# A change to a kernel

A Trainium2 kernel in raw Bass. Each change is traced through the code before it is run; then its result is given, and at the end why.

## The inputs

The reference program's inputs, by name, type and shape:

~~~text
x: float32 [8, 512, 512]
ctx_1024: float32 [8, 120, 512]
L0_xattn_Wk: float32 [512, 512]
L0_xattn_Wv: float32 [512, 512]
L0_xattn_bv: float32 [512]
L0_xattn_Wq: float32 [512, 512]
L0_xattn_bq: float32 [512]
L0_xattn_Wo: float32 [512, 512]
L0_xattn_bo: float32 [512]
L0_ffn_Wg: float32 [512, 8]
L0_ffn_bg: float32 [8]
L0_ffn_W1: float32 [8, 512, 512]
L0_ffn_b1: float32 [8, 512]
L0_ffn_W2: float32 [8, 512, 512]
L0_ffn_b2: float32 [8, 512]
~~~

## The kernel

This version passes the check below. Parts that the changes do not touch are left out, as marked.

~~~python
import concourse.bass as bass
from concourse import mybir
from contextlib import ExitStack
F32 = mybir.dt.float32
BF16 = mybir.dt.bfloat16
I32 = mybir.dt.int32
ALU = mybir.AluOpType
ACT = mybir.ActivationFunctionType
AX = mybir.AxisListType
P = 128
D = 512
C = D // P
B = 8
S = 512
K = 120
E = 8
T = B * S
EPS = 1e-5
SCALE = float(D) ** -0.5
NT = T // P
U = 8
G = 4
NTURN = NT // U
ROW = D + 4
SPAN = P + T
DUMMY = E * SPAN
NJ = (T + E * (P - 1)) // P
R = 3
NJTURN = NJ // R
OOB = T + 1
def need(eng, sem, value):
    if not (isinstance(value, int) and value <= 0):
        eng.wait_ge(sem, value)
def wait_apart(eng, sem, value, waits):
    if isinstance(value, int):
        return need(eng, sem, value)
    eng.wait_ge(sem, value)
    eng.sem_inc(waits, 1)
class Count:
    def __init__(self, sem, base=0):
        self.sem, self.base, self.n = sem, base, 0
    def inc(self, ins):
        self.n += 1
        return ins.then_inc(self.sem, 1)
    @property
    def value(self):
        return self.base + self.n
def is_tile(t):
    return not isinstance(t, int) or 0 <= t < NT
def build(nc, x, ctx_in, Wk, Wv, bv, Wq, bq, Wo, bo, Wg, bg, W1, b1, W2, b2, out):
    x_rows = x.rearrange("b s d -> (b s) d")
    out_rows = out.rearrange("b s d -> (b s) d")
    routed = nc.dram_tensor("routed_rows", (E * SPAN + P, ROW), F32, kind="Internal").ap()
    ctx = ExitStack()
    with ctx:
        def sb(name, shape, dt=F32):
            return ctx.enter_context(nc.sbuf_tensor(name, shape, dt))
        def sem(name):
            return ctx.enter_context(nc.semaphore(name))
# ... lines 60 to 63 left out
        work = sb("work", [P, U * ROW + 4 * D])
        key_bias = sb("key_bias", [1, B * P])
        val_gate = sb("value_gate_columns", [K, B * E])
        ident = sb("identity", [P, P])
        ones_f = sb("ones_f32", [P, P])
        ones_h = sb("ones_bf16", [P, P], BF16)
        before = sb("strictly_before", [P, P], BF16)
        wg_sb = sb("gate_weights", [P, C, E])
        bg_bc = sb("gate_bias", [P, E])
        gate_sum = sb("gate_weight_sums", [P, E])
        vg_bias = sb("value_gate_bias", [P, E])
        slot_base = sb("slot_base", [P, E])
        first_pick = sb("first_pick_rank", [P, E])
        half = sb("minus_half", [P, NT])
        brow12 = sb("bias_rows", [3 * C, P])
# ... lines 79 to 86 left out
        ve2 = sb("var_eps_x1", [P, U])
        rstd1 = sb("rstd_x", [P, NT])
        std1 = sb("std_x", [P, NT])
        negm1 = sb("neg_mean_x", [P, NT])
# ... lines 91 to 93 left out
        rinv = sb("row_sum_inverses", [P, U])
        za = sb("gate_from_x", [P, U, E])
        z = sb("gate_logits", [P, U, E])
        dm = sb("mean_difference", [P, G])
        zt = sb("gate_scratch", [P, G, E])
        zm = sb("gate_max", [P, G])
        pick = sb("expert_one_hot", [P, G, E], BF16)
        seen = sb("picks_seen", [P, G + 1, E], BF16)
        slot_f = sb("slot_float", [P, G])
        slot_i = sb("slot_index", [P, U], I32)
        cnt = sb("expert_counts", [P, E])
        ti = sb("tiles_int", [P, E], I32)
# ... lines 106 to 112 left out
        rows = work[:, 0:U * ROW].rearrange("p (u r) -> p u r", u=U)
# ... lines 114 to 122 left out
        wv_sb, wo_sb = (w_of[:, 6, m, :].rearrange("p (c n) -> p c n", c=C) for m in range(2))
# ... lines 124 to 126 left out
        bo_cb = w_of[:, 3, 0, D:2 * D].rearrange("p (c t) -> p c t", c=C)
# ... lines 128 to 131 left out
        def carve(n):
            at[0] += n
            return work[:, at[0] - n:at[0]]
# ... lines 135 to 141 left out
        bank = [ctx.enter_context(nc.psum_tensor(f"bank{n}", [P, D], F32)) for n in range(8)]
        ld = {n: sem(f"loaded_{n}") for n in ("wk", "wq", "ctx", "wv", "wo", "wg", "bias", "bo", "bg")}
# ... lines 144 to 146 left out
        consts = sem("constants_ready")
        pool_seq = sem("pool_sequence")
        dve_seq = sem("vector_sequence")
        pool_waits = sem("pool_waits_passed")
        dve_waits = sem("vector_waits_passed")
        pre_mm = sem("preparation_products")
        pre_act = sem("preparation_copies_act")
        pre_dve = sem("preparation_copies_dve")
# ... lines 155 to 166 left out
        pv_done = sem("values_mixed")
        x1_done = sem("x1_done")
        stats2 = sem("stats_of_x1")
        scal2 = sem("scales_of_x1")
        picked = sem("experts_picked")
        ranked = sem("ranks_done")
        slotted = sem("slots_ready")
        sent = [sem(f"rows_routed_{g}") for g in range(2)]
        counted = sem("experts_counted")
        tabled = sem("tile_table_ready")
        row_in = [sem(f"row_tile_loaded_{r}") for r in range(R)]
        xn2_ready = sem("xn2_ready")
# ... lines 179 to 187 left out
        out_done = sem("output_tile_ready")
        out_sent = [sem(f"output_sent_{r}") for r in range(R)]
        NCONST = 11
        jobs = (["dve"] + ["act"] * (C + 1 + B + C + C + 2 + 2 * C + 2) + ["dve"] * (3 + 2 * B))
        J_BIAS = 0
        J_KQ = 1
        J_U = J_KQ + C
        J_CTX = J_U + 1
        J_WOT = J_CTX + B
        J_OV = J_WOT + C
        J_WOG = J_OV + C
        J_WVG = J_WOG + 1
        J_KEYS = J_WVG + 1
        J_KB = J_KEYS + 2 * C
        J_VB = J_KB + 2
        J_VGB = J_VB + 1
        J_GSUM = J_VGB + 1
        J_VAL = J_GSUM + 1
        NJOBS = J_VAL + 2 * B
        assert NJOBS == len(jobs)
        def copied(eng, n):
            same = sum(1 for who in jobs[:n + 1] if who == jobs[n])
            eng.wait_ge(pre_act if jobs[n] == "act" else pre_dve, same)
        block = ctx.enter_context(nc.Block())
        @block.sync
        def _(sp):
            def chunked(w):
                return w.rearrange("(c p) n -> p c n", p=P)
            def load_expert(e):
                sp.dma_start(w_of[:, e, 0, :].rearrange("p (c n) -> p c n", c=C), chunked(W1[e])).then_inc(w_in, 16)
                sp.dma_start(w_of[:, e, 1, :].rearrange("p (c n) -> p c n", c=C), chunked(W2[e])).then_inc(w_in, 16)
# ... lines 219 to 232 left out
            def load_x(t, u):
                need(sp, x1_done, 2 * t - 2 * U + 2)
                sp.dma_start(xs[:, u, :], x_rows[bass.ds(t * P, P), :]).then_inc(x_in[u], 16)
# ... lines 236 to 263 left out
        def _(pool):
            seq = Count(pool_seq)
            def link(ins):
                seq.inc(ins)
                pool.wait_ge(pool_seq, seq.value)
            pool.sem_inc(res_ready, R)
            nc.gpsimd.memset(ones_f[:, :], 1.0).then_inc(consts, 1)
            nc.gpsimd.memset(ones_h[:, :], 1.0).then_inc(consts, 1)
            nc.gpsimd.memset(half[:, :], -0.5).then_inc(consts, 1)
            nc.gpsimd.memset(key_bias[:, :], 0.0).then_inc(consts, 1)
            nc.gpsimd.memset(seen[:, 0, :], 0.0).then_inc(consts, 1)
            link(nc.gpsimd.memset(ident[:, :], 0.0))
            nc.gpsimd.affine_select(out=ident[:, :], in_=ident[:, :], compare_op=ALU.not_equal, fill=1.0, base=0,
                                    pattern=[[-1, P]], channel_multiplier=1).then_inc(consts, 1)
            link(nc.gpsimd.memset(before[:, :], 1.0))
            nc.gpsimd.affine_select(out=before[:, :], in_=before[:, :], compare_op=ALU.is_gt, fill=0.0, base=0,
                                    pattern=[[1, P]], channel_multiplier=-1).then_inc(consts, 1)
            nc.gpsimd.iota(slot_base[:, :], pattern=[[SPAN, E]], base=P, channel_multiplier=0,
                           allow_small_or_imprecise_dtypes=True).then_inc(consts, 1)
            nc.gpsimd.iota(first_pick[:, :], pattern=[[-1, E]], base=E, channel_multiplier=0,
                           allow_small_or_imprecise_dtypes=True).then_inc(consts, 1)
            nc.gpsimd.iota(jota[:, :], pattern=[[1, NJ]], base=0, channel_multiplier=0,
                           allow_small_or_imprecise_dtypes=True).then_inc(consts, 1)
            nc.gpsimd.iota(eota[:, :], pattern=[[1, E]], base=0, channel_multiplier=0,
                           allow_small_or_imprecise_dtypes=True).then_inc(consts, 1)
# ... lines 289 to 300 left out
            nc.gpsimd.tensor_tensor(nmr1[:, :], negm1[:, :], rstd1[:, :], ALU.mult).then_inc(scal1, 1)
            nc.gpsimd.tensor_tensor(std1[:, :], ve1[:, :], rstd1[:, :], ALU.mult).then_inc(scal1, 1)
            def scale(c, n, g):
                gs = slice(G * g, G * (g + 1))
                wait_apart(pool, stats2, n + 1, pool_waits)
                c.inc(nc.gpsimd.tensor_scalar(ve2[:, gs], mv2[:, gs, 1], EPS, 1.0, ALU.add, ALU.mult))
                c.inc(nc.gpsimd.tensor_scalar(rows[:, gs, D], mv2[:, gs, 0], -1.0, 0.0, ALU.mult, ALU.add))
                wait_apart(pool, pool_seq, c.value, pool_waits)
                nc.gpsimd.tensor_tensor(rows[:, gs, D + 1], ve2[:, gs], half[:, 0:G], ALU.pow).then_inc(scal2, 1)
            def route(n, g):
                wait_apart(pool, slotted, n + 1, pool_waits)
                for j in range(G * g, G * (g + 1)):
                    pool.indirect_dma_start(routed, bass.IndirectOffsetOnAxis(ap=slot_i[:, j:j + 1], axis=0),
                                            rows[:, j, :], None).then_inc(sent[g], 16)
            def renumber(c, i, g):
                gs = slice(G * g, G * (g + 1))
                wait_apart(pool, sent[g], i * 16 * G + 16 * G, pool_waits)
                c.inc(nc.gpsimd.tensor_scalar(ids[:, gs], ids[:, gs], float(P * U), 1.0, ALU.add, ALU.mult))
                wait_apart(pool, pool_seq, c.value, pool_waits)
            per_turn = 2 * 3
            start = seq.value
            with pool.Fori(0, NTURN) as i:
                c = Count(pool_seq, start + i * per_turn)
# ... lines 324 to 329 left out
            def normalise(j, r, turn):
                wait_apart(pool, row_in[r], 16 * turn + 16, pool_waits)
                wait_apart(pool, tx2_done, j, pool_waits)
                nc.gpsimd.tensor_scalar(xn2, rrow[r][:, 0:D], rrow[r][:, D:D + 1], rrow[r][:, D + 1:D + 2],
                                        ALU.add, ALU.mult).then_inc(xn2_ready, 1)
                wait_apart(pool, out_sent[r], 16 * turn, pool_waits)
                ex = pool.value_load(table[0:1, 2, bass.ds(j, 1)], min_val=0, max_val=(E - 1) * D)
                nc.gpsimd.tensor_copy(out_id[:, r:r + 1], rrow[r][:, D + 2:D + 3].bitcast(I32))
                nc.gpsimd.tensor_tensor(res[r], rrow[r][:, 0:D], vals[:, bass.ds(ex, D)],
                                        ALU.add).then_inc(res_ready, 1)
            def send(j, r):
                wait_apart(pool, out_done, j + 1, pool_waits)
                pool.indirect_dma_start(out_rows, bass.IndirectOffsetOnAxis(ap=out_id[:, r:r + 1], axis=0),
                                        res[r], None, bounds_check=T - 1, oob_is_err=False).then_inc(out_sent[r], 16)
# ... lines 344 to 357 left out
        def _(act):
# ... lines 359 to 365 left out
            def copy(n, dst, src, scale=1.0):
                assert jobs[n] == "act"
                act.wait_ge(pre_mm, n + 1)
                nc.scalar.activation(dst, src, ACT.Copy, scale=scale).then_inc(pre_act, 1)
# ... lines 370 to 395 left out
            def normalise(t, j, turn):
                act.wait_ge(x_in[j], turn * 16 + 16)
                need(act, tx_done, t - 1)
                nc.scalar.activation(xn[j % 2], xs[:, j, :], ACT.Identity, bias=nmr1[:, bass.ds(t, 1)],
                                     scale=rstd1[:, bass.ds(t, 1)]).then_inc(xn_ready, 1)
            def xT(t, j):
                act.wait_ge(tx_done, t + 1)
                need(act, s_done, t)
                nc.scalar.activation(xnT, bank[0][:, :].rearrange("p (c t) -> p c t", c=C),
                                     ACT.Copy).then_inc(xT_done, 1)
            def exp(t, j):
                act.wait_ge(s_read, 2 * t + 2)
                need(act, pt_done, t - 1)
                nc.scalar.activation(prob[j % 2], bank[2 + j % 2][:, 0:K], ACT.Exp, bias=negmax[:, j:j + 1],
                                     accum_out=rowsum[:, j:j + 1]).then_inc(exp_done, 1)
            def pT(t, j):
                act.wait_ge(pt_done, t + 1)
                need(act, pv_done, t - 1)
                nc.scalar.activation(probT[j % 2], bank[4 + j % 2][0:K, 0:P], ACT.Copy).then_inc(pT_done, 1)
            def step(k, j, turn):
                if is_tile(k):
                    normalise(k, j, turn)
                    xT(k, j)
                if is_tile(k - 1):
                    exp(k - 1, (j - 1) % U)
                if is_tile(k - 2):
                    pT(k - 2, (j - 2) % U)
            act.wait_ge(scal1, 2)
            act.wait_ge(pre_mm, NJOBS)
            for k in range(U):
                step(k, k, 0)
            with act.Fori(1, NTURN) as i:
                for j in range(U):
                    step(i * U + j, j, i)
            for k in range(NT, NT + 3):
                step(k, k % U, NTURN)
            act.wait_ge(tabled, 1)
            act.wait_ge(sent[1], 16 * G * NTURN)
            def x2T_copy(j):
                act.wait_ge(tx2_done, j + 1)
                act.wait_ge(h_done, j)
                nc.scalar.activation(x2T, bank[0][:, :].rearrange("p (c t) -> p c t", c=C),
                                     ACT.Copy).then_inc(x2T_done, 1)
            def gelu(j):
                act.wait_ge(hb_done, j + 1)
                act.wait_ge(tg_done, j)
                nc.scalar.activation(gel, hid, ACT.Gelu).then_inc(g_done, 1)
            def gT_copy(j):
                act.wait_ge(tg_done, j + 1)
                act.wait_ge(y_done, j)
                nc.scalar.activation(gelT, bank[2][:, :].rearrange("p (c t) -> p c t", c=C),
                                     ACT.Copy).then_inc(gT_done, 1)
# ... lines 448 to 458 left out
        def _(dve):
            seq = Count(dve_seq)
            def link(ins):
                seq.inc(ins)
                dve.wait_ge(dve_seq, seq.value)
            def ready(n):
                assert jobs[n] == "dve"
                dve.wait_ge(pre_mm, n + 1)
            n = J_BIAS
            ready(n)
            nc.vector.tensor_copy(bcol[:, :], bank[n % 8][:, 0:3 * C]).then_inc(pre_dve, 1)
            dve.wait_ge(pre_dve, 1)
            link(nc.vector.tensor_copy(bv_bc, bcol[:, C:2 * C].unsqueeze(2).to_broadcast([P, C, P])))
            link(nc.vector.tensor_copy(bo_cb, bcol[:, 2 * C:3 * C].unsqueeze(2).to_broadcast([P, C, P])))
            for n in range(NT // G):
                dve.wait_ge(xg_in[n % 2], 16 * (n // 2 + 1))
                for u in range(G):
                    seq.inc(nc.vector.bn_stats(stats[:, u, :], xs[:, G * (n % 2) + u, :]))
                dve.wait_ge(dve_seq, seq.value)
                for u in range(G):
                    nc.vector.bn_aggr(mv1[:, G * n + u, :], stats[:, u, :]).then_inc(stats1, 1)
                dve.wait_ge(stats1, G * (n + 1))
            dve.wait_ge(ld["wg"], 16)
            keys4 = keys[:, :].rearrange("p (b c k) -> p b c k", b=B, c=C)
            for c in range(C):
                link(nc.vector.tensor_copy(keys4[:, :, c, K:P], wg_sb[:, c:c + 1, :].to_broadcast([P, B, E])))
            n = J_VB
            ready(n)
            dve.wait_ge(ld["bo"], 16)
            nc.vector.tensor_tensor(val_bias, bank[n % 8][:, :], bo_bc, ALU.add).then_inc(pre_dve, 1)
            for n, dst in ((J_VGB, vg_bias), (J_GSUM, gate_sum)):
                ready(n)
                nc.vector.tensor_copy(dst[:, :], bank[n % 8][:, 0:E]).then_inc(pre_dve, 1)
            dve.wait_ge(pre_dve, 4)
            for b in range(B):
                n = J_VAL + 2 * b
# ... lines 495 to 499 left out
                nc.vector.tensor_tensor(val_gate[:, E * b:E * (b + 1)], bank[n % 8][0:K, 0:E], vg_bias[0:K, :],
                                        ALU.add).then_inc(pre_dve, 1)
            dve.wait_ge(ld["bg"], 16)
            dve.wait_ge(scal1, 2)
            def done(c):
                wait_apart(dve, dve_seq, c.value, dve_waits)
            def pick_experts(c, n, g):
                gs = slice(G * g, G * (g + 1))
                def link(ins):
                    c.inc(ins)
                    dve.wait_ge(dve_seq, c.value)
                def over_e(a):
                    return a.unsqueeze(2).to_broadcast([P, G, E])
                def over_t(a):
                    return a.unsqueeze(1).to_broadcast([P, G, E])
                dve.wait_ge(scal2, n + 1)
                link(nc.vector.tensor_tensor(dm[:, :], rows[:, gs, D], negm1[:, bass.ds(n * G, G)], ALU.subtract))
                link(nc.vector.tensor_tensor(zt[:, :, :], over_t(gate_sum[:, :]), over_e(dm[:, :]), ALU.mult))
                link(nc.vector.tensor_tensor(zt[:, :, :], zt[:, :, :], z[:, gs, :], ALU.add))
                link(nc.vector.tensor_tensor(zt[:, :, :], zt[:, :, :], over_e(rows[:, gs, D + 1]), ALU.mult))
                link(nc.vector.tensor_tensor(zt[:, :, :], zt[:, :, :], over_t(bg_bc[:, :]), ALU.add))
                link(nc.vector.tensor_reduce(zm[:, :], zt[:, :, :], AX.X, ALU.max))
                link(nc.vector.tensor_tensor(zt[:, :, :], zt[:, :, :], over_e(zm[:, :]), ALU.is_equal))
                link(nc.vector.tensor_tensor(zt[:, :, :], zt[:, :, :], over_t(first_pick[:, :]), ALU.mult))
                link(nc.vector.tensor_reduce(zm[:, :], zt[:, :, :], AX.X, ALU.max))
                link(nc.vector.tensor_tensor(pick[:, :, :], over_t(first_pick[:, :]), over_e(zm[:, :]), ALU.is_equal))
                for q in range(G):
                    ins = nc.vector.tensor_tensor(seen[:, q + 1, :], seen[:, q, :], pick[:, q, :], ALU.add)
                    if q < G - 1:
                        link(ins)
                    else:
                        ins.then_inc(picked, 1)
            def place(c, n, g):
                gs = slice(G * g, G * (g + 1))
                def link(ins):
                    c.inc(ins)
                    dve.wait_ge(dve_seq, c.value)
                dve.wait_ge(ranked, n + 1)
                link(nc.vector.tensor_tensor(zt[:, :, :], bank[1][:, 0:G * E].rearrange("p (t e) -> p t e", t=G),
                                             slot_base[:, :].unsqueeze(1).to_broadcast([P, G, E]), ALU.add))
                link(nc.vector.tensor_tensor(zt[:, :, :], zt[:, :, :], pick[:, :, :], ALU.mult))
                link(nc.vector.tensor_reduce(slot_f[:, :], zt[:, :, :], AX.X, ALU.add))
                link(nc.vector.tensor_copy(seen[:, 0, :], seen[:, G, :]))
                nc.vector.tensor_copy(slot_i[:, gs], slot_f[:, :]).then_inc(slotted, 1)
            def read_scores(t, j):
                dve.wait_ge(s_done, t + 1)
                nc.vector.tensor_scalar(za[:, j, :], bank[2 + j % 2][:, K:P], std1[:, bass.ds(t, 1)], None,
                                        ALU.mult).then_inc(s_read, 1)
                nc.vector.tensor_reduce(negmax[:, j:j + 1], bank[2 + j % 2][:, 0:K], AX.X, ALU.max,
                                        negate=True).then_inc(s_read, 1)
            def mixed(c, t, j, turn):
                dve.wait_ge(exp_done, t + 1)
                c.inc(nc.vector.reciprocal(rinv[:, j:j + 1], rowsum[:, j:j + 1]))
                dve.wait_ge(dve_seq, c.value)
                dve.wait_ge(pv_done, t + 1)
                nc.vector.scalar_tensor_tensor(z[:, j, :], bank[4 + j % 2][:, P:P + E], rinv[:, j:j + 1],
                                               za[:, j, :], ALU.mult, ALU.add).then_inc(x1_done, 1)
                need(dve, sent[j // G], 16 * G * turn)
                nc.vector.scalar_tensor_tensor(rows[:, j, 0:D], bank[6 + j % 2][:, :], rinv[:, j:j + 1],
                                               xs[:, j, :], ALU.mult, ALU.add).then_inc(x1_done, 1)
                dve.wait_ge(x1_done, 2 * t + 2)
                c.inc(nc.vector.bn_stats(stats[:, j, :], rows[:, j, 0:D]))
                done(c)
                ins = nc.vector.bn_aggr(mv2[:, j, :], stats[:, j, :])
                if j % G == G - 1:
                    ins.then_inc(stats2, 1)
                else:
                    c.inc(ins)
            def step(c, k, j, turn):
                if is_tile(k - 1):
                    read_scores(k - 1, (j - 1) % U)
                if is_tile(k - 3):
                    mixed(c, k - 3, (j - 3) % U, turn if j >= 3 else turn - 1)
                if j % G == G - 1 and is_tile(k - 7):
                    pick_experts(c, 2 * turn + (j - 7) // G, (j - 7) // G % 2)
                if j % G == 0 and is_tile(k - 8):
                    place(c, 2 * turn + (j - 8) // G, (j - 8) // G % 2)
            for k in range(U):
                step(seq, k, k, 0)
            per_turn = U + 2 * U - 2 + 2 * (10 + G - 1 + 4)
            start = seq.value
            with dve.Fori(1, NTURN) as i:
                c = Count(dve_seq, start + i * per_turn - per_turn)
                for j in range(U):
                    step(c, i * U + j, j, i)
                assert c.n == per_turn, c.n
            c = Count(dve_seq, start + (NTURN - 1) * per_turn)
            for k in range(NT, NT + U + 1):
                step(c, k, k % U, k // U)
            def link(ins):
                c.inc(ins)
                dve.wait_ge(dve_seq, c.value)
            dve.wait_ge(counted, 1)
            link(nc.vector.tensor_copy(cnt[:, :], bank[0][:, 0:E]))
            link(nc.vector.tensor_scalar(ti[:, :], cnt[:, :], float(P - 1), None, ALU.add))
            link(nc.vector.tensor_single_scalar(ti[:, :], ti[:, :], P.bit_length() - 1, ALU.arith_shift_right))
            link(nc.vector.tensor_copy(cum[:, 0, :], ti[:, :]))
# ... lines 597 to 621 left out
            def bias(j):
                ex = dve.value_load(table[0:1, 2, bass.ds(j, 1)], min_val=0, max_val=(E - 1) * D)
                dve.wait_ge(h_done, j + 1)
                dve.wait_ge(g_done, j)
                nc.vector.tensor_tensor(hid, bank[1][:, :], keys[:, bass.ds(ex, D)], ALU.add).then_inc(hb_done, 1)
            def finish(j, r):
                dve.wait_ge(y_done, j + 1)
                dve.wait_ge(res_ready, j + 1 + R)
                nc.vector.tensor_tensor(res[r], bank[3][:, :], res[r], ALU.add).then_inc(out_done, 1)
# ... lines 631 to 641 left out
        def _(pe):
            mm = nc.tensor.matmul
            pe.wait_ge(consts, NCONST)
            def free(n):
                if n >= 8:
                    copied(pe, n - 8)
            pe.wait_ge(ld["bias"], 48)
            n = J_BIAS
            nc.tensor.transpose(bank[n % 8][:, 0:3 * C], brow12[:, :], ident[0:3 * C, 0:3 * C]).then_inc(pre_mm, 1)
            pe.wait_ge(ld["wk"], 16)
            pe.wait_ge(ld["wq"], 16)
            for k in range(C):
                n = J_KQ + k
# ... lines 655 to 685 left out
            for k in range(C):
                n = J_OV + k
                free(n)
                for e in range(C):
                    last = mm(bank[n % 8][:, :], wv_sb[:, e, P * k:P * (k + 1)], woT[:, e, :],
                              start=(e == 0), stop=(e == C - 1))
                last.then_inc(pre_mm, 1)
            pe.wait_ge(ld["wg"], 16)
            n = J_WOG
            free(n)
            for c in range(C):
                for e in range(C):
                    last = mm(bank[n % 8][:, E * c:E * (c + 1)], wo_sb[:, e, P * c:P * (c + 1)], wg_sb[:, e, :],
                              start=(e == 0), stop=(e == C - 1))
            last.then_inc(pre_mm, 1)
            n = J_WVG
            free(n)
# ... lines 703 to 736 left out
            for e in range(C):
                mm(bank[n % 8][:, 0:E], bv_bc[:, e, :], wo_gate[:, e, :], start=(e == 0), stop=False)
            for e in range(C):
                last = mm(bank[n % 8][:, 0:E], bo_cb[:, e, :], wg_sb[:, e, :], start=False, stop=(e == C - 1))
            last.then_inc(pre_mm, 1)
            n = J_GSUM
            free(n)
            for e in range(C):
                last = mm(bank[n % 8][:, 0:E], ones_f[:, :], wg_sb[:, e, :], start=(e == 0), stop=(e == C - 1))
            last.then_inc(pre_mm, 1)
            for k in range(C):
                copied(pe, J_OV + k)
# ... lines 749 to 759 left out
            def transpose_x(t, j):
                pe.wait_ge(xn_ready, t + 1)
                need(pe, xT_done, t)
                for c in range(C):
                    last = nc.tensor.transpose(bank[0][:, P * c:P * (c + 1)], xn[j % 2][:, P * c:P * (c + 1)],
                                               ident[:, :])
                last.then_inc(tx_done, 1)
            def scores(t, j, b):
                pe.wait_ge(xT_done, t + 1)
                for c in range(C):
                    mm(bank[2 + j % 2][:, 0:P], xnT[:, c, :], keys[:, bass.ds((b * C + c) * P, P)],
                       start=(c == 0), stop=False)
                mm(bank[2 + j % 2][:, 0:P], ones_f[0:1, :], key_bias[:, bass.ds(b * P, P)],
                   start=False, stop=True).then_inc(s_done, 1)
            def transpose_p(t, j):
                pe.wait_ge(exp_done, t + 1)
                need(pe, x1_done, 2 * t - 3)
                nc.tensor.transpose(bank[4 + j % 2][0:K, 0:P], prob[j % 2], ident[:, :]).then_inc(pt_done, 1)
            def mix(t, j, b):
                pe.wait_ge(pT_done, t + 1)
                need(pe, x1_done, 2 * t - 2)
                mm(bank[4 + j % 2][:, P:P + E], probT[j % 2], val_gate[:, bass.ds(b * E, E)], start=True, stop=True)
                mm(bank[6 + j % 2][:, :], probT[j % 2], vals[0:K, bass.ds(b * D, D)], start=True, stop=True)\
                    .then_inc(pv_done, 1)
            def rank(n):
                pe.wait_ge(picked, n + 1)
                o = bank[1][:, 0:G * E]
                mm(o, before[:, :], pick[:, :, :].rearrange("p t e -> p (t e)"), start=True, stop=False)
                mm(o, ones_h[:, :], seen[:, 0:G, :].rearrange("p t e -> p (t e)"), start=False, stop=True)\
                    .then_inc(ranked, 1)
            def step(k, j, turn):
                if is_tile(k):
                    transpose_x(k, j)
                if is_tile(k - 1):
                    scores(k - 1, (j - 1) % U, 2 * turn + (j - 1) // G)
                if is_tile(k - 2):
                    transpose_p(k - 2, (j - 2) % U)
                if is_tile(k - 3):
                    mix(k - 3, (j - 3) % U, 2 * turn + (j - 3) // G)
                if j % G == G - 1 and is_tile(k - 7):
                    rank(2 * turn + (j - 7) // G)
            for k in range(U):
                step(k, k, 0)
            with pe.Fori(1, NTURN) as i:
                for j in range(U):
                    step(i * U + j, j, i)
            for k in range(NT, NT + U):
                step(k, k % U, k // U)
            pe.wait_ge(slotted, 2 * NTURN)
            mm(bank[0][:, 0:E], ones_h[:, :], seen[:, 0, :], start=True, stop=True).then_inc(counted, 1)
            pe.wait_ge(tabled, 1)
            pe.wait_ge(w_in, 16 * 2 * E)
            def transpose_x2(j):
                pe.wait_ge(xn2_ready, j + 1)
                pe.wait_ge(x2T_done, j)
                for c in range(C):
                    last = nc.tensor.transpose(bank[0][:, P * c:P * (c + 1)], xn2[:, P * c:P * (c + 1)], ident[:, :])
                last.then_inc(tx2_done, 1)
            def up(j, ex):
                pe.wait_ge(x2T_done, j + 1)
                pe.wait_ge(hb_done, j)
                for c in range(C):
                    last = mm(bank[1][:, :], x2T[:, c, :], wall[:, bass.ds(ex + c * D, D)],
                              start=(c == 0), stop=(c == C - 1))
                last.then_inc(h_done, 1)
            def transpose_g(j):
                pe.wait_ge(g_done, j + 1)
                pe.wait_ge(gT_done, j)
                for c in range(C):
                    last = nc.tensor.transpose(bank[2][:, P * c:P * (c + 1)], gel[:, P * c:P * (c + 1)], ident[:, :])
                last.then_inc(tg_done, 1)
            def down(j, ex):
                pe.wait_ge(gT_done, j + 1)
                pe.wait_ge(out_done, j)
                for c in range(C):
                    last = mm(bank[3][:, :], gelT[:, c, :], wall[:, bass.ds(ex + (C + c) * D, D)],
                              start=(c == 0), stop=(c == C - 1))
                last.then_inc(y_done, 1)
            def expert(j):
                return pe.value_load(table[0:1, 1, bass.ds(j, 1)], min_val=0, max_val=(E - 1) * 2 * C * D)
# ... lines 840 to 852 left out
_INS = ["x", "ctx_1024", "L0_xattn_Wk", "L0_xattn_Wv", "L0_xattn_bv", "L0_xattn_Wq", "L0_xattn_bq", "L0_xattn_Wo",
        "L0_xattn_bo", "L0_ffn_Wg", "L0_ffn_bg", "L0_ffn_W1", "L0_ffn_b1", "L0_ffn_W2", "L0_ffn_b2"]
def kernel(**inputs):
# ... lines 856 to 860 left out
    for name in _INS:
        a = np.ascontiguousarray(inputs[name])
        arrays[f"in_{name}"] = a
        args.append(nc.dram_tensor(f"in_{name}", a.shape, mybir.dt.from_np(a.dtype), kind="ExternalInput").ap())
    args.append(nc.dram_tensor("out_x", (B, S, D), F32, kind="ExternalOutput").ap())
# ... lines 866 to 869 left out
~~~

## The check

Each version is built for the chip and then run in the instruction-level simulator with its race detector on. The run must end, and the outputs must be finite and agree with the reference within bounds. A version can fail by a data race, a semaphore race, a deadlock, NaN or inf, wrong values, a read of memory that it has not written, or a refusal by the build. The simulator fills memory that was never written with NaN and refuses most reads of bytes that still belong to an earlier tile.

## Change 1, to the kernel above

~~~diff
--- before.py
+++ after.py
@@ -2,7 +2,7 @@
 from concourse import mybir
 from contextlib import ExitStack
 F32 = mybir.dt.float32
-BF16 = mybir.dt.bfloat16
+F16 = mybir.dt.float16
 I32 = mybir.dt.int32
 ALU = mybir.AluOpType
 ACT = mybir.ActivationFunctionType
@@ -66,13 +66,13 @@
         val_gate = sb("value_gate_columns", [K, B * E])
         ident = sb("identity", [P, P])
         ones_f = sb("ones_f32", [P, P])
-        ones_h = sb("ones_bf16", [P, P], BF16)
-        before = sb("strictly_before", [P, P], BF16)
+        ones_h = sb("ones_f16", [P, P], F16)
+        before = sb("strictly_before", [P, P], F16)
         wg_sb = sb("gate_weights", [P, C, E])
         bg_bc = sb("gate_bias", [P, E])
-        gate_sum = sb("gate_weight_sums", [P, E])
+        wg_mid = sb("gate_weights_centred", [P, C, E])
         vg_bias = sb("value_gate_bias", [P, E])
-        slot_base = sb("slot_base", [P, E])
+        base_row = sb("expert_base_rows", [P, E])
         first_pick = sb("first_pick_rank", [P, E])
         half = sb("minus_half", [P, NT])
         brow12 = sb("bias_rows", [3 * C, P])
@@ -94,12 +94,13 @@
         rinv = sb("row_sum_inverses", [P, U])
         za = sb("gate_from_x", [P, U, E])
         z = sb("gate_logits", [P, U, E])
-        dm = sb("mean_difference", [P, G])
+        zs = sb("gate_logits_scaled", [P, G, E])
+        zl = sb("gate_logits_biased", [P, G, E])
         zt = sb("gate_scratch", [P, G, E])
         zm = sb("gate_max", [P, G])
-        pick = sb("expert_one_hot", [P, G, E], BF16)
-        seen = sb("picks_seen", [P, G + 1, E], BF16)
-        slot_f = sb("slot_float", [P, G])
+        pick = sb("expert_one_hot", [P, G, E], F16)
+        picks = sb("group_picks", [P, E], F16)
+        seen = sb("picks_seen", [P, 2, E], F16)
         slot_i = sb("slot_index", [P, U], I32)
         cnt = sb("expert_counts", [P, E])
         ti = sb("tiles_int", [P, E], I32)
@@ -167,11 +168,12 @@
         pv_done = sem("values_mixed")
         x1_done = sem("x1_done")
         stats2 = sem("stats_of_x1")
-        scal2 = sem("scales_of_x1")
+        scal2 = sem("logits_ready")
         picked = sem("experts_picked")
         ranked = sem("ranks_done")
         slotted = sem("slots_ready")
         sent = [sem(f"rows_routed_{g}") for g in range(2)]
+        pairs_counted = sem("picks_all_seen")
         counted = sem("experts_counted")
         tabled = sem("tile_table_ready")
         row_in = [sem(f"row_tile_loaded_{r}") for r in range(R)]
@@ -188,9 +190,10 @@
         out_done = sem("output_tile_ready")
         out_sent = [sem(f"output_sent_{r}") for r in range(R)]
         NCONST = 11
-        jobs = (["dve"] + ["act"] * (C + 1 + B + C + C + 2 + 2 * C + 2) + ["dve"] * (3 + 2 * B))
+        jobs = (["dve"] + ["dve"] + ["act"] * (C + 1 + B + C + C + 2 + 2 * C + 2) + ["dve"] * (2 + 2 * B))
         J_BIAS = 0
-        J_KQ = 1
+        J_GSUM = 1
+        J_KQ = 2
         J_U = J_KQ + C
         J_CTX = J_U + 1
         J_WOT = J_CTX + B
@@ -201,8 +204,7 @@
         J_KB = J_KEYS + 2 * C
         J_VB = J_KB + 2
         J_VGB = J_VB + 1
-        J_GSUM = J_VGB + 1
-        J_VAL = J_GSUM + 1
+        J_VAL = J_VGB + 1
         NJOBS = J_VAL + 2 * B
         assert NJOBS == len(jobs)
         def copied(eng, n):
@@ -271,14 +273,15 @@
             nc.gpsimd.memset(ones_h[:, :], 1.0).then_inc(consts, 1)
             nc.gpsimd.memset(half[:, :], -0.5).then_inc(consts, 1)
             nc.gpsimd.memset(key_bias[:, :], 0.0).then_inc(consts, 1)
-            nc.gpsimd.memset(seen[:, 0, :], 0.0).then_inc(consts, 1)
+            nc.gpsimd.iota(seen[:, 0, :], pattern=[[SPAN // P, E]], base=1, channel_multiplier=0,
+                           allow_small_or_imprecise_dtypes=True).then_inc(consts, 1)
             link(nc.gpsimd.memset(ident[:, :], 0.0))
             nc.gpsimd.affine_select(out=ident[:, :], in_=ident[:, :], compare_op=ALU.not_equal, fill=1.0, base=0,
                                     pattern=[[-1, P]], channel_multiplier=1).then_inc(consts, 1)
             link(nc.gpsimd.memset(before[:, :], 1.0))
             nc.gpsimd.affine_select(out=before[:, :], in_=before[:, :], compare_op=ALU.is_gt, fill=0.0, base=0,
                                     pattern=[[1, P]], channel_multiplier=-1).then_inc(consts, 1)
-            nc.gpsimd.iota(slot_base[:, :], pattern=[[SPAN, E]], base=P, channel_multiplier=0,
+            nc.gpsimd.iota(base_row[:, :], pattern=[[SPAN, E]], base=P, channel_multiplier=0,
                            allow_small_or_imprecise_dtypes=True).then_inc(consts, 1)
             nc.gpsimd.iota(first_pick[:, :], pattern=[[-1, E]], base=E, channel_multiplier=0,
                            allow_small_or_imprecise_dtypes=True).then_inc(consts, 1)
@@ -304,9 +307,15 @@
                 gs = slice(G * g, G * (g + 1))
                 wait_apart(pool, stats2, n + 1, pool_waits)
                 c.inc(nc.gpsimd.tensor_scalar(ve2[:, gs], mv2[:, gs, 1], EPS, 1.0, ALU.add, ALU.mult))
+                wait_apart(pool, pool_seq, c.value, pool_waits)
+                c.inc(nc.gpsimd.tensor_tensor(rows[:, gs, D + 1], ve2[:, gs], half[:, 0:G], ALU.pow))
+                wait_apart(pool, pool_seq, c.value, pool_waits)
+                c.inc(nc.gpsimd.tensor_tensor(zs[:, :, :], z[:, gs, :],
+                                              rows[:, gs, D + 1].unsqueeze(2).to_broadcast([P, G, E]), ALU.mult))
+                wait_apart(pool, pool_seq, c.value, pool_waits)
+                nc.gpsimd.tensor_tensor(zl[:, :, :], zs[:, :, :], bg_bc[:, :].unsqueeze(1).to_broadcast([P, G, E]),
+                                        ALU.add).then_inc(scal2, 1)
                 c.inc(nc.gpsimd.tensor_scalar(rows[:, gs, D], mv2[:, gs, 0], -1.0, 0.0, ALU.mult, ALU.add))
-                wait_apart(pool, pool_seq, c.value, pool_waits)
-                nc.gpsimd.tensor_tensor(rows[:, gs, D + 1], ve2[:, gs], half[:, 0:G], ALU.pow).then_inc(scal2, 1)
             def route(n, g):
                 wait_apart(pool, slotted, n + 1, pool_waits)
                 for j in range(G * g, G * (g + 1)):
@@ -317,7 +326,8 @@
                 wait_apart(pool, sent[g], i * 16 * G + 16 * G, pool_waits)
                 c.inc(nc.gpsimd.tensor_scalar(ids[:, gs], ids[:, gs], float(P * U), 1.0, ALU.add, ALU.mult))
                 wait_apart(pool, pool_seq, c.value, pool_waits)
-            per_turn = 2 * 3
+            pool.wait_ge(ld["bg"], 16)
+            per_turn = 2 * 5
             start = seq.value
             with pool.Fori(0, NTURN) as i:
                 c = Count(pool_seq, start + i * per_turn)
@@ -413,8 +423,9 @@
                 need(act, pv_done, t - 1)
                 nc.scalar.activation(probT[j % 2], bank[4 + j % 2][0:K, 0:P], ACT.Copy).then_inc(pT_done, 1)
             def step(k, j, turn):
+                if is_tile(k + 1):
+                    normalise(k + 1, (j + 1) % U, turn + (j + 1) // U)
                 if is_tile(k):
-                    normalise(k, j, turn)
                     xT(k, j)
                 if is_tile(k - 1):
                     exp(k - 1, (j - 1) % U)
@@ -422,13 +433,13 @@
                     pT(k - 2, (j - 2) % U)
             act.wait_ge(scal1, 2)
             act.wait_ge(pre_mm, NJOBS)
-            for k in range(U):
-                step(k, k, 0)
+            for k in range(-1, U - 1):
+                step(k, k % U, k // U)
             with act.Fori(1, NTURN) as i:
                 for j in range(U):
-                    step(i * U + j, j, i)
-            for k in range(NT, NT + 3):
-                step(k, k % U, NTURN)
+                    step(i * U + j - 1, (j - 1) % U, i + (j - 1) // U)
+            for k in range(NT - 1, NT + 3):
+                step(k, k % U, k // U)
             act.wait_ge(tabled, 1)
             act.wait_ge(sent[1], 16 * G * NTURN)
             def x2T_copy(j):
@@ -470,6 +481,11 @@
             dve.wait_ge(pre_dve, 1)
             link(nc.vector.tensor_copy(bv_bc, bcol[:, C:2 * C].unsqueeze(2).to_broadcast([P, C, P])))
             link(nc.vector.tensor_copy(bo_cb, bcol[:, 2 * C:3 * C].unsqueeze(2).to_broadcast([P, C, P])))
+            n = J_GSUM
+            ready(n)
+            dve.wait_ge(ld["wg"], 16)
+            nc.vector.scalar_tensor_tensor(wg_mid[:, :, :], bank[n % 8][:, 0:C * E].rearrange("p (c e) -> p c e", c=C),
+                                           -1.0 / D, wg_sb[:, :, :], ALU.mult, ALU.add).then_inc(pre_dve, 1)
             for n in range(NT // G):
                 dve.wait_ge(xg_in[n % 2], 16 * (n // 2 + 1))
                 for u in range(G):
@@ -478,17 +494,17 @@
                 for u in range(G):
                     nc.vector.bn_aggr(mv1[:, G * n + u, :], stats[:, u, :]).then_inc(stats1, 1)
                 dve.wait_ge(stats1, G * (n + 1))
-            dve.wait_ge(ld["wg"], 16)
+            dve.wait_ge(pre_dve, 2)
             keys4 = keys[:, :].rearrange("p (b c k) -> p b c k", b=B, c=C)
             for c in range(C):
-                link(nc.vector.tensor_copy(keys4[:, :, c, K:P], wg_sb[:, c:c + 1, :].to_broadcast([P, B, E])))
+                link(nc.vector.tensor_copy(keys4[:, :, c, K:P], wg_mid[:, c:c + 1, :].to_broadcast([P, B, E])))
             n = J_VB
             ready(n)
             dve.wait_ge(ld["bo"], 16)
             nc.vector.tensor_tensor(val_bias, bank[n % 8][:, :], bo_bc, ALU.add).then_inc(pre_dve, 1)
-            for n, dst in ((J_VGB, vg_bias), (J_GSUM, gate_sum)):
-                ready(n)
-                nc.vector.tensor_copy(dst[:, :], bank[n % 8][:, 0:E]).then_inc(pre_dve, 1)
+            n = J_VGB
+            ready(n)
+            nc.vector.tensor_copy(vg_bias[:, :], bank[n % 8][:, 0:E]).then_inc(pre_dve, 1)
             dve.wait_ge(pre_dve, 4)
             for b in range(B):
                 n = J_VAL + 2 * b
@@ -504,7 +520,6 @@
             def done(c):
                 wait_apart(dve, dve_seq, c.value, dve_waits)
             def pick_experts(c, n, g):
-                gs = slice(G * g, G * (g + 1))
                 def link(ins):
                     c.inc(ins)
                     dve.wait_ge(dve_seq, c.value)
@@ -513,22 +528,12 @@
                 def over_t(a):
                     return a.unsqueeze(1).to_broadcast([P, G, E])
                 dve.wait_ge(scal2, n + 1)
-                link(nc.vector.tensor_tensor(dm[:, :], rows[:, gs, D], negm1[:, bass.ds(n * G, G)], ALU.subtract))
-                link(nc.vector.tensor_tensor(zt[:, :, :], over_t(gate_sum[:, :]), over_e(dm[:, :]), ALU.mult))
-                link(nc.vector.tensor_tensor(zt[:, :, :], zt[:, :, :], z[:, gs, :], ALU.add))
-                link(nc.vector.tensor_tensor(zt[:, :, :], zt[:, :, :], over_e(rows[:, gs, D + 1]), ALU.mult))
-                link(nc.vector.tensor_tensor(zt[:, :, :], zt[:, :, :], over_t(bg_bc[:, :]), ALU.add))
-                link(nc.vector.tensor_reduce(zm[:, :], zt[:, :, :], AX.X, ALU.max))
-                link(nc.vector.tensor_tensor(zt[:, :, :], zt[:, :, :], over_e(zm[:, :]), ALU.is_equal))
+                link(nc.vector.tensor_reduce(zm[:, :], zl[:, :, :], AX.X, ALU.max))
+                link(nc.vector.tensor_tensor(zt[:, :, :], zl[:, :, :], over_e(zm[:, :]), ALU.is_equal))
                 link(nc.vector.tensor_tensor(zt[:, :, :], zt[:, :, :], over_t(first_pick[:, :]), ALU.mult))
                 link(nc.vector.tensor_reduce(zm[:, :], zt[:, :, :], AX.X, ALU.max))
-                link(nc.vector.tensor_tensor(pick[:, :, :], over_t(first_pick[:, :]), over_e(zm[:, :]), ALU.is_equal))
-                for q in range(G):
-                    ins = nc.vector.tensor_tensor(seen[:, q + 1, :], seen[:, q, :], pick[:, q, :], ALU.add)
-                    if q < G - 1:
-                        link(ins)
-                    else:
-                        ins.then_inc(picked, 1)
+                nc.vector.tensor_tensor(pick[:, :, :], over_t(first_pick[:, :]), over_e(zm[:, :]),
+                                        ALU.is_equal).then_inc(picked, 1)
             def place(c, n, g):
                 gs = slice(G * g, G * (g + 1))
                 def link(ins):
@@ -536,11 +541,12 @@
                     dve.wait_ge(dve_seq, c.value)
                 dve.wait_ge(ranked, n + 1)
                 link(nc.vector.tensor_tensor(zt[:, :, :], bank[1][:, 0:G * E].rearrange("p (t e) -> p t e", t=G),
-                                             slot_base[:, :].unsqueeze(1).to_broadcast([P, G, E]), ALU.add))
-                link(nc.vector.tensor_tensor(zt[:, :, :], zt[:, :, :], pick[:, :, :], ALU.mult))
-                link(nc.vector.tensor_reduce(slot_f[:, :], zt[:, :, :], AX.X, ALU.add))
-                link(nc.vector.tensor_copy(seen[:, 0, :], seen[:, G, :]))
-                nc.vector.tensor_copy(slot_i[:, gs], slot_f[:, :]).then_inc(slotted, 1)
+                                             pick[:, :, :], ALU.mult))
+                with nc.allow_low_precision(reason="row numbers and counts below 64 are exact"):
+                    nc.vector.tensor_reduce(slot_i[:, gs], zt[:, :, :], AX.X, ALU.add).then_inc(slotted, 1)
+                    link(nc.vector.tensor_reduce(picks[:, :], pick[:, :, :].rearrange("p t e -> p e t"), AX.X,
+                                                 ALU.add))
+                link(nc.vector.tensor_tensor(seen[:, 1 - g, :], seen[:, g, :], picks[:, :], ALU.add))
             def read_scores(t, j):
                 dve.wait_ge(s_done, t + 1)
                 nc.vector.tensor_scalar(za[:, j, :], bank[2 + j % 2][:, K:P], std1[:, bass.ds(t, 1)], None,
@@ -566,17 +572,17 @@
                 else:
                     c.inc(ins)
             def step(c, k, j, turn):
+                if j % G == 1 and is_tile(k - 9):
+                    place(c, 2 * turn + (j - 9) // G, (j - 9) // G % 2)
                 if is_tile(k - 1):
                     read_scores(k - 1, (j - 1) % U)
                 if is_tile(k - 3):
                     mixed(c, k - 3, (j - 3) % U, turn if j >= 3 else turn - 1)
                 if j % G == G - 1 and is_tile(k - 7):
                     pick_experts(c, 2 * turn + (j - 7) // G, (j - 7) // G % 2)
-                if j % G == 0 and is_tile(k - 8):
-                    place(c, 2 * turn + (j - 8) // G, (j - 8) // G % 2)
             for k in range(U):
                 step(seq, k, k, 0)
-            per_turn = U + 2 * U - 2 + 2 * (10 + G - 1 + 4)
+            per_turn = U + 2 * U - 2 + 2 * (4 + 3)
             start = seq.value
             with dve.Fori(1, NTURN) as i:
                 c = Count(dve_seq, start + i * per_turn - per_turn)
@@ -584,13 +590,14 @@
                     step(c, i * U + j, j, i)
                 assert c.n == per_turn, c.n
             c = Count(dve_seq, start + (NTURN - 1) * per_turn)
-            for k in range(NT, NT + U + 1):
+            for k in range(NT, NT + U):
                 step(c, k, k % U, k // U)
             def link(ins):
                 c.inc(ins)
                 dve.wait_ge(dve_seq, c.value)
+            nc.vector.engine_nop().then_inc(pairs_counted, 1)
             dve.wait_ge(counted, 1)
-            link(nc.vector.tensor_copy(cnt[:, :], bank[0][:, 0:E]))
+            link(nc.vector.tensor_tensor(cnt[:, :], bank[1][:, 0:E], base_row[:, :], ALU.subtract))
             link(nc.vector.tensor_scalar(ti[:, :], cnt[:, :], float(P - 1), None, ALU.add))
             link(nc.vector.tensor_single_scalar(ti[:, :], ti[:, :], P.bit_length() - 1, ALU.arith_shift_right))
             link(nc.vector.tensor_copy(cum[:, 0, :], ti[:, :]))
@@ -648,6 +655,12 @@
             pe.wait_ge(ld["bias"], 48)
             n = J_BIAS
             nc.tensor.transpose(bank[n % 8][:, 0:3 * C], brow12[:, :], ident[0:3 * C, 0:3 * C]).then_inc(pre_mm, 1)
+            pe.wait_ge(ld["wg"], 16)
+            n = J_GSUM
+            for c in range(C):
+                for e in range(C):
+                    last = mm(bank[n % 8][:, E * c:E * (c + 1)], ones_f[:, :], wg_sb[:, e, :], start=(e == 0), stop=(e == C - 1))
+            last.then_inc(pre_mm, 1)
             pe.wait_ge(ld["wk"], 16)
             pe.wait_ge(ld["wq"], 16)
             for k in range(C):
@@ -690,12 +703,12 @@
                     last = mm(bank[n % 8][:, :], wv_sb[:, e, P * k:P * (k + 1)], woT[:, e, :],
                               start=(e == 0), stop=(e == C - 1))
                 last.then_inc(pre_mm, 1)
-            pe.wait_ge(ld["wg"], 16)
             n = J_WOG
             free(n)
+            copied(pe, J_GSUM)
             for c in range(C):
                 for e in range(C):
-                    last = mm(bank[n % 8][:, E * c:E * (c + 1)], wo_sb[:, e, P * c:P * (c + 1)], wg_sb[:, e, :],
+                    last = mm(bank[n % 8][:, E * c:E * (c + 1)], wo_sb[:, e, P * c:P * (c + 1)], wg_mid[:, e, :],
                               start=(e == 0), stop=(e == C - 1))
             last.then_inc(pre_mm, 1)
             n = J_WVG
@@ -737,12 +750,7 @@
             for e in range(C):
                 mm(bank[n % 8][:, 0:E], bv_bc[:, e, :], wo_gate[:, e, :], start=(e == 0), stop=False)
             for e in range(C):
-                last = mm(bank[n % 8][:, 0:E], bo_cb[:, e, :], wg_sb[:, e, :], start=False, stop=(e == C - 1))
-            last.then_inc(pre_mm, 1)
-            n = J_GSUM
-            free(n)
-            for e in range(C):
-                last = mm(bank[n % 8][:, 0:E], ones_f[:, :], wg_sb[:, e, :], start=(e == 0), stop=(e == C - 1))
+                last = mm(bank[n % 8][:, 0:E], bo_cb[:, e, :], wg_mid[:, e, :], start=False, stop=(e == C - 1))
             last.then_inc(pre_mm, 1)
             for k in range(C):
                 copied(pe, J_OV + k)
@@ -781,11 +789,14 @@
                 mm(bank[4 + j % 2][:, P:P + E], probT[j % 2], val_gate[:, bass.ds(b * E, E)], start=True, stop=True)
                 mm(bank[6 + j % 2][:, :], probT[j % 2], vals[0:K, bass.ds(b * D, D)], start=True, stop=True)\
                     .then_inc(pv_done, 1)
-            def rank(n):
+            def rank(n, g):
                 pe.wait_ge(picked, n + 1)
                 o = bank[1][:, 0:G * E]
                 mm(o, before[:, :], pick[:, :, :].rearrange("p t e -> p (t e)"), start=True, stop=False)
-                mm(o, ones_h[:, :], seen[:, 0:G, :].rearrange("p t e -> p (t e)"), start=False, stop=True)\
+                for q in range(G - 1):
+                    mm(bank[1][:, E * (q + 1):E * G], ones_h[:, :], pick[:, q:q + 1, :].to_broadcast([P, G - 1 - q, E]),
+                       start=False, stop=False)
+                mm(o, ones_h[:, :], seen[:, g:g + 1, :].to_broadcast([P, G, E]), start=False, stop=True)\
                     .then_inc(ranked, 1)
             def step(k, j, turn):
                 if is_tile(k):
@@ -796,8 +807,8 @@
                     transpose_p(k - 2, (j - 2) % U)
                 if is_tile(k - 3):
                     mix(k - 3, (j - 3) % U, 2 * turn + (j - 3) // G)
-                if j % G == G - 1 and is_tile(k - 7):
-                    rank(2 * turn + (j - 7) // G)
+                if j % G == 0 and is_tile(k - 8):
+                    rank(2 * turn + (j - 8) // G, (j - 8) // G % 2)
             for k in range(U):
                 step(k, k, 0)
             with pe.Fori(1, NTURN) as i:
@@ -805,8 +816,8 @@
                     step(i * U + j, j, i)
             for k in range(NT, NT + U):
                 step(k, k % U, k // U)
-            pe.wait_ge(slotted, 2 * NTURN)
-            mm(bank[0][:, 0:E], ones_h[:, :], seen[:, 0, :], start=True, stop=True).then_inc(counted, 1)
+            pe.wait_ge(pairs_counted, 1)
+            mm(bank[1][:, 0:E], ones_h[:, :], seen[:, 0, :], start=True, stop=True).then_inc(counted, 1)
             pe.wait_ge(tabled, 1)
             pe.wait_ge(w_in, 16 * 2 * E)
             def transpose_x2(j):
~~~

### Trace

1. Hunks in order.
- BF16 becomes F16 for `ones_h`, `before`, `pick`, `picks` and `seen`. `gate_sum`, `dm` and `slot_f` go; `wg_mid`, `zs`, `zl`, `picks` and `base_row` come. `seen` shrinks to two slots.
- Semaphore `pairs_counted` is added. Job `J_GSUM` moves to index 1.
- Pool: `seen[:, 0, :]` is filled by iota. `scale` computes logits into `zs` and `zl`, and its mean write moves last. `per_turn` becomes 10, with a wait on `ld["bg"]`.
- Scalar: `normalise` runs one tile ahead.
- Vector: `wg_mid` is made early; `pick_experts` and `place` are shortened; `place` moves to step k-9; the count comes from bank 1.
- Tensor: GSUM products are early, `wg_mid` replaces `wg_sb`, `rank` uses broadcasts at step k-8, and the count goes into bank 1.

2. Job numbering. `jobs` is 2 dve, then 4+1+8+4+4+2+8+2 = 33 act, then 2+16 dve: 53. J_VB = 2+33 = 35, J_VAL = 37, NJOBS = 37+16 = 53. On `pre_dve`, BIAS is 1, GSUM 2, VB 3 and VGB 4, so `dve.wait_ge(pre_dve, 4)` still fits. Banks follow n % 8, with `free(n)` shifting alike.

3. Is `wg_mid` written before it is read? The Vector write increments `pre_dve` to 2. The tensor engine has `copied(pe, J_GSUM)` before WOG, and the Vector engine has `dve.wait_ge(pre_dve, 2)` before `keys4`. Its operands are one PSUM tensor and one SBUF tensor, so the one-PSUM-input limit holds. The Vector engine now waits for `ld["wg"]` before the x statistics; the issue of that load is left out, so no cycle can be shown.

4. Do the values agree? `wg_mid` is the weight minus its column mean, so mean terms vanish from x, values and biases, and rstd times z plus `bg_bc` is the logit. `seen` starts at 1+33e; summed over 128 ones it is 128+4224e, which is `base_row`. The largest entry is 232 plus at most 32, or 264, exact in F16. Group columns get `before` times their pick, earlier picks, and `seen`. Only the first product has start=True, so the others add. The rhs of the new products is three-dimensional against a two-dimensional output with equal counts (8·3, 8·2, 8·1, 8·4); no printed rule refuses it.

5. Scalar shift. k = -1 gives `normalise(0, 0, 0)`. The lead-in reaches tile 7. The loop at i=1, j=0 is step(7, 7, 0), giving `normalise(8, 0, 1)`; i=3, j=7 normalises 31. The tail, k = 31 to 34, does xT(31), exp(31) and pT(31). `normalise(t)` needs `tx_done` t-1, that is tile t-2, whose own inputs are earlier. No cycle.

6. Vector loop. Picks use 4 counted instructions and places 3: 8+14+14 = 36 equals `per_turn`. pick(0) is at k=7, rank(0) at 8, place(0) at 9. Last: pick(7) at 35, rank(7) at 36, place(7) at 37, inside `range(NT, NT + U)`. rank(n) reads `seen[:, g]`, written at place(n-1), k=4n+5, and waited for there before pick(n) at 4n+7. `pick` is overwritten at 4n+11, after place(n). place(7) has g=1 and writes slot 0, waited on before the `engine_nop`, and the count reads slot 0. Bank 1 is read by then. Closed.

7. Is `zl`, a single buffer, safe? scale(1) waits for `stats2` 2, raised after tile 7 at k=10; pick(0) read `zl` at k=7 with waited links. `z` slot 0 is rewritten at k=11, after `dve.wait_ge(scal2, n + 1)` at k=7. Closed.

8. The moved mean write. Pool counted instructions in `scale`: ve2, pow, zs, mean, so 4, plus renumber's 1, giving 5 per group and 10 per turn; the count is right. Order now: `ALU.add).then_inc(scal2, 1)`, then `c.inc(nc.gpsimd.tensor_scalar(rows[:, gs, D], mv2[:, gs, 0], ...))`, and the function ends. Formerly a wait on `c.value` followed that write, and the pow that raised `scal2` came after it.

9. Who reads `rows[:, gs, D]`? `route` sends `rows[:, j, :]`, all ROW columns, by indirect DMA. Its only wait is `slotted` n+1. That chain is `scal2` → pick → `picked` → `ranked` → `slotted`, and `scal2` is raised by the instruction before the mean write. So `slotted` does not cover column D. Does issue order cover it? The Trainium skill's GPSIMD page says consecutive Pool instructions do not wait for each other's completion across the cores, and that completion gates only what waits on its semaphore. The DMA issued from that queue therefore needs a wait or an explicit drain that covers the mean write, and `route` has none. `renumber` does wait after its write, yet it itself waits for `sent[g]`, so for its own group it follows route.

10. Could another wait fall between? The loop body is left out. scale(1) placed ahead of route(0), with renumber(0) ahead of route(1), would supply `pool_seq` waits. Without such a wait the DMA of group 0 follows scale(0) with the mean write unordered, in every turn.

11. A second reader meets the same gap. The mean write reads `mv2[:, gs, 0]`; the next turn's `bn_aggr` writes it. At k=11 the Vector engine holds `scal2` 1 and `sent[0]` 64, neither raised by the mean write's completion. The order again hangs on the missing wait.

12. Remaining spots. `slot_i` is rewritten after `mixed` waited on `sent`; `bg_bc` is covered by `pool.wait_ge(ld["bg"], 16)`; the int32 and F16 reductions stand in `allow_low_precision`.

13. Weighing. Arithmetic, counts and schedules hold. The fault likely to be met is the unordered pair of the mean write into `rows[:, gs, D]` and the routing DMA, in the first turn. The hidden loop order leaves some chance of an incidental wait. A data race is forecast.

Verdict before the run: it fails with a data race (chance of passing: 39 in 100).

### Result

The version failed with a data race.

~~~text
RaceCondition: Single-core race (core 0)
READ(work) without proper synchronization with prior op WRITE(work) which is Pool instruction #41, but this READ is only synchronized with Pool instructions through #40. The current op is SDMA packets on SWDGE queue 0 (qPoolDynamic) engines 0,1,2,3,4,5,6,7,8,9,10,11,12,13,14,15 (#9 on engine 0).
Prior Instruction I-378 :  PL TensorScalarPtr out=[dt.float32@work_set+512:[[6176, 128], [516, 4]]] in=[dt.float32@mean_var_x1_set:[[16, 128], [2, 4]], -1, 0] op0=AluOpType.mult reverse0=False op1=AluOpType.add reverse1=False apply_transpose=False is_tensor_scalar_addr=False is_scalar_tensor_tensor=False is_tensor_tensor_scan=False negate_second_output=False  update:S[pool_sequence]++1
Current Instruction I-383 :  PL DMACopy out=[dt.float32@routed_rows_set:[[516, 33920], [1, 516]]] in=[dt.float32@work_set:[[6176, 128], [1, 516]], dt.int32@slot_index_set:[[8, 128], [1, 1]], R[Pool_last_index_381]] queue=qPoolDynamic mode=Copy oob_is_err=True cce_op=AluOpType.bypass single_packet=False ant_dge_precooked=False  update:S[rows_routed_0]+=16
~~~

## Trying a fix

Steps 8 to 10 found this fault. Pool #41, I-378, is the mean write into `rows[:, gs, D]`, float column 512 of `work`. The SWDGE read I-383 in `route` is synchronised only through #40, the `zl` add that raises `scal2`.

~~~diff
--- before.py
+++ after.py
@@ -308,4 +308,5 @@
                 wait_apart(pool, stats2, n + 1, pool_waits)
                 c.inc(nc.gpsimd.tensor_scalar(ve2[:, gs], mv2[:, gs, 1], EPS, 1.0, ALU.add, ALU.mult))
+                c.inc(nc.gpsimd.tensor_scalar(rows[:, gs, D], mv2[:, gs, 0], -1.0, 0.0, ALU.mult, ALU.add))
                 wait_apart(pool, pool_seq, c.value, pool_waits)
                 c.inc(nc.gpsimd.tensor_tensor(rows[:, gs, D + 1], ve2[:, gs], half[:, 0:G], ALU.pow))
@@ -316,5 +317,4 @@
                 nc.gpsimd.tensor_tensor(zl[:, :, :], zs[:, :, :], bg_bc[:, :].unsqueeze(1).to_broadcast([P, G, E]),
                                         ALU.add).then_inc(scal2, 1)
-                c.inc(nc.gpsimd.tensor_scalar(rows[:, gs, D], mv2[:, gs, 0], -1.0, 0.0, ALU.mult, ALU.add))
             def route(n, g):
                 wait_apart(pool, slotted, n + 1, pool_waits)
~~~

The mean write now precedes the first `pool_seq` wait, whose value counts it, so `scal2` and then `slotted` cover column D before the DMA, and the read of `mv2` before the next `bn_aggr`. `scale` still counts four instructions and waits as often, so `per_turn` stays 10. The remaining risk is a later fault, at the final count or in left-out lines, that this race hid; the printed chains there look closed. Chance of passing: 88 in 100.

The patched version passed the check.

The run confirms that counting the mean write before a `pool_seq` wait that precedes `scal2` removes the race, and no later fault showed; the patched version was not run on a chip. The patch cures the fault. It gives up the overlap of the mean write with the expert pick; all else in the change stays. Placing the mean write just before the `zs` product would also put it under a wait.

## Why change 1 failed

The skill page says that a Pool instruction's completion gates what waits on its semaphore; for the race detector, queue order does not order the mean write before the DMA's read here. Before the change, a wait on `c.value` stood between the mean write and `ALU.pow`, which raised the hand-off.

The failing version was not run on a chip, and no wait guarantees that the write has landed.

The trace in hindsight. Step 9 decided it.

The counts that hold: 53 jobs, 10 increments of `pool_seq` and 36 of `dve_seq` per turn, and the largest `seen` entry 232 + 32 = 264.

Step 10 left open, because the loop body is left out, whether a later `scale` or `renumber` might supply a wait. The first result settles it for group 0: no such wait covers the mean write before the DMA.

Step 11's second gap, `mv2` rewritten by `bn_aggr`, is not named in the message. The patched version closes it too: the mean write completes before `scal2` rises, and `pick_experts` waits for `scal2` at k=7, ahead of the `bn_aggr` at k=11.

To carry over. When a Pool write is moved behind the instruction that raises the hand-off semaphore, check every later reader of those bytes, an indirect DMA on the same queue included, and every later writer of the bytes that the moved instruction reads, for a wait that covers that instruction's own completion.
